# A change to a kernel

A Trainium2 kernel in raw Bass. Each change is traced through the code before it is run; then its result is given, and at the end why.

## The inputs

From the reference program:

~~~python
kernel_name = 'mk_seq_preln_d1_jaxref_r2_f092b4'
_drawn_inputs = setup_inputs
def setup_inputs(seed: int=0):
    np.random.seed(seed)
    _w = jnp.asarray
    def _L0_attn_setup():
        import jax, jax.numpy as jnp
        import numpy as np
        import math
        B, L, D, N = (8, 2048, 512, 16)
        key = jax.random.key(seed)
        k1, k2, k3, k4, k5, k6 = jax.random.split(key, 6)
        return {'x': jax.random.normal(k1, (B, L, D), dtype=jnp.float32), 'delta': jax.random.normal(k2, (D, N, 1), dtype=jnp.float32), 'alpha': jax.random.normal(k3, (D, N, 1), dtype=jnp.float32), 'beta': jax.random.normal(k4, (D, N, 1), dtype=jnp.float32), 'gamma': jax.random.normal(k5, (D, N), dtype=jnp.float32), 'omega': jax.random.normal(k6, (D,), dtype=jnp.float32)}
    _L0_attn_in = _L0_attn_setup()
    def _L0_ffn_setup():
        import jax, jax.numpy as jnp
        import numpy as np
        SL, BS, HS = (1024, 4, 512)
        FF = 2048
        E, RANK, TOPK = (8, 64, 2)
        key = jax.random.key(seed)
        ks = jax.random.split(key, 7)
        s = 0.02
        return {'x': jax.random.normal(ks[0], (SL, BS, HS), jnp.float32), 'expert_weights': jax.random.uniform(ks[1], (SL * BS, TOPK), jnp.float32), 'expert_indices': jax.random.randint(ks[2], (SL * BS, TOPK), 0, E).astype(jnp.int32), 'w1_A': jax.random.normal(ks[3], (E * RANK, HS), jnp.float32) * s, 'w1_B': jax.random.normal(ks[4], (E * RANK, FF), jnp.float32) * s, 'w2_A': jax.random.normal(ks[5], (E * RANK, FF), jnp.float32) * s, 'w2_B': jax.random.normal(ks[6], (E * RANK, HS), jnp.float32) * s}
    _L0_ffn_in = _L0_ffn_setup()
    _d = {'L0_attn_x': _L0_attn_in['x'], 'L0_attn_delta': _L0_attn_in['delta'], 'L0_attn_alpha': _L0_attn_in['alpha'], 'L0_attn_beta': _L0_attn_in['beta'], 'L0_attn_gamma': _L0_attn_in['gamma'], 'L0_attn_omega': _L0_attn_in['omega'], 'L0_ffn_expert_weights': _L0_ffn_in['expert_weights'], 'L0_ffn_expert_indices': _L0_ffn_in['expert_indices'], 'L0_ffn_w1_A': _L0_ffn_in['w1_A'], 'L0_ffn_w1_B': _L0_ffn_in['w1_B'], 'L0_ffn_w2_A': _L0_ffn_in['w2_A'], 'L0_ffn_w2_B': _L0_ffn_in['w2_B']}
    _x0 = _d['L0_attn_x']
    _d['L0_attn_x'] = jax.random.normal(jax.random.fold_in(jax.random.key(seed), 1), (8, 4096, 512), dtype=_x0.dtype)
    del _x0
    return _d
def setup_inputs(seed=0):
    import zlib
    import numpy as np
    out = dict(_drawn_inputs(seed))
    spreads = {}
    factors = {'L0_ffn_expert_weights': 8.0,
     'L0_ffn_w1_A': 8.0,
     'L0_ffn_w1_B': 8.0,
     'L0_ffn_w2_A': 8.0,
     'L0_ffn_w2_B': 8.0}
    for name, (base, spread) in spreads.items():
        noise = np.random.default_rng([zlib.crc32(name.encode()), seed]).standard_normal(out[name].shape)
        drawn = base * np.exp(spread * noise) if base else spread * noise
        out[name] = jnp.asarray(drawn.astype(out[name].dtype))
    for name, factor in factors.items():
        out[name] = (out[name] * factor).astype(out[name].dtype)
    return out
~~~

## The kernel

This version passes the check below. Parts that the changes do not touch are left out, as marked.

~~~python
from contextlib import ExitStack
import concourse.bass as bass
from concourse import mybir
F32 = mybir.dt.float32
I32 = mybir.dt.int32
ALU = mybir.AluOpType
ACT = mybir.ActivationFunctionType
AX_X = mybir.AxisListType.X
P = 128
FAR = 1e36
TINY = 1e-30
EPS = 1e-5
def wait(eng, sem, value):
    if isinstance(value, int) and value <= 0:
        return
    eng.wait_ge(sem, value)
# ... lines 17 to 20 left out
def hold(eng, sem, value, met):
    now(eng, value)
    eng.wait_ge(met, 1)
    wait(eng, sem, value)
def build(nc, x, delta, alpha, beta, gamma, omega, ew, ei, w1a, w1b, w2a, w2b, out, ei_experts=8):
    B, L, D = x.shape
    N = gamma.shape[1]
    CH = L // P
    HB = P // CH
    NH = B // HB
    DG = D // P
    R = B * CH
    UC = P // N
    NU = D // UC
    UT = P // UC
    KD = 2 * UC
    NK = D // KD
    SB = KD // 2
    BT = UT // 2
    NT = NH * DG
    NB = NT * BT
    QB = UC // 2
    CR = 2 * P
    LR = 4
    LBUF = 4
    TB = 4
    NL = P // LR
    LR2 = 4
    PIECES = 16
    PR = P // PIECES
    YP = CH // PR
    ZR = P // 4
    assert UC == 8 and NH == 2 and HB * NH == B and NL % LBUF == 0
    E = ei_experts
    RANK = w1a.shape[0] // E
    T = ei.shape[0]
    TK = ei.shape[1]
    FF = w1b.shape[1]
    ER = E * RANK
    KC = D // P
    FC = FF // P
    TT = T // P
    SQ = 4
    NSEND = TK * TT
    QT = 2 * P
    NQ = (T * TK + E * (QT - 1)) // QT
    NSC = NQ * QT // P
    SL = NQ * QT
# ... lines 69 to 75 left out
    o_rows = out.rearrange("b (c s) d -> s (b c) d", s=P)
    o_tok = out.rearrange("b l d -> (b l) d")
    ctx = ExitStack()
    with ctx:
        def sb(name, shape, dt=F32):
            return ctx.enter_context(nc.sbuf_tensor(name, shape, dt))
        def sem(name):
            return ctx.enter_context(nc.semaphore(name))
        taps_d = nc.dram_tensor("taps_d", [NK, SB, P + ZR, 2], F32).ap()
        decay_d = nc.dram_tensor("decay_d", [NK, P, N, KD], F32).ap()
        y_d = nc.dram_tensor("y_d", [T + 1, D], F32).ap()
# ... lines 87 to 92 left out
        cen = sb("cen", [P, 2, UC, P])
# ... lines 94 to 105 left out
        ident = sb("ident", [P, P])
        own = sb("own", [P, UC])
# ... lines 108 to 112 left out
        cen_row = cen[:].rearrange("p k d r -> p (k d r)")
        xn_row = xn[:].rearrange("p k d r -> p (k d r)")
        par = cen_row[0:NU, 0:8 * P].rearrange("p (a b) -> p a b", a=8)
        zero = xn_row[:, D + 2 * NQ * E:D + 2 * NQ * E + 4 * ZR].rearrange("p (a z) -> p a z", a=2)
        o = D + 2 * NQ * E + 4 * ZR
        slot_init = xn_row[0:NSC, o:o + 2 * P].rearrange("c (p w) -> c p w", w=2)
        assert o + 2 * P <= 2 * UC * P
# ... lines 120 to 134 stand in the diff
        o += LR2 * D
# ... lines 136 to 142 stand in the diff
        tok_x = wide[:].rearrange("p (k h d) -> p k h d", k=2, h=2)
        turned_taps = wide[0:SB // 2, :].rearrange("p (h k i d) -> p h k i d", h=TB, k=2, d=2)
        taps_in = wide[:].rearrange("p (s m) -> p s m", s=SB)
        w1bs = wb_row[:, KC * ER:].rearrange("p (k f) -> p k f", k=2)
        act_h = cen_row.rearrange("p (k f t) -> p k f t", k=2, t=QT)
        tok_t = xn_row[:, 0:KC * QT].rearrange("p (c t) -> p c t", c=KC)
        w2as = xn_row[:, KC * QT:KC * QT + FC * RANK].rearrange("p (f r) -> p f r", f=FC)
        w1as = dk[:, 0, :].rearrange("p (c r) -> p c r", c=KC)
        route_a = carry[:].rearrange("p k c -> p (k c)")[:, 4 * D:4 * D + QT]
        route_o = carry[:].rearrange("p k c -> p (k c)")[:, 0:4 * D].rearrange("p (k h d) -> p k h d", k=2, h=2)
        route_y = chunk_s[:, 0, :]
        assert 4 * D + QT <= 2 * (UC + 1) * P
        carry_row = carry[:].rearrange("p k c -> p (k c)")
        hot = carry_row[:, 0:3 * E * TT].rearrange("p (k e j) -> p k e j", k=3, e=E)
        o = 3 * E * TT
        rank_in = carry_row[:, o:o + E * TT].rearrange("p (e j) -> p e j", e=E)
        o += E * TT
        tmp_e = carry_row[:, o:o + E * TT].rearrange("p (e j) -> p e j", e=E)
        o += E * TT
        e_of = carry_row[:, o:o + E * TT].rearrange("p (e j) -> p e j", e=E)
        o += E * TT
# ... lines 164 to 189 left out
        pick_s = sb("pick_s", [P, 4], I32)
# ... lines 191 to 194 left out
        ps = ctx.enter_context(nc.psum_tensor("ps", [P, 8, 512], F32))
# ... lines 196 to 211 left out
        s_load2 = [sem(f"s_load2{k}") for k in range(LR2)]
        s_free2 = sem("s_free2")
# ... lines 214 to 220 left out
        s_xn = sem("s_xn")
# ... lines 222 to 225 left out
        s_ca = sem("s_ca")
        s_st = sem("s_st")
        s_pe = sem("s_pe")
# ... lines 229 to 235 stand in the diff
        s_rt = sem("s_rt")
        s_rp = sem("s_rp")
        s_slot0 = sem("s_slot0")
# ... lines 239 to 241 left out
        s_wl = sem("s_wl")
        s_wt = sem("s_wt")
        s_wc = sem("s_wc")
# ... lines 245 to 267 left out
        s_pk = sem("s_pk")
        s_s = [sem(f"s_s{k}") for k in range(4)]
        NCONST = 30
# ... lines 271 to 281 stand in the diff
            return xb_row[:, bass.ds(row, P), bass.ds(col, UC)]
        def over_tiles(eng, tile, after_rows=None):
            tile(0, 0, True, False)
            tile(1, 1, False, True)
            tile(2, 0, False, True)
            with eng.Fori(2, TT // 2 + 1) as p:
# ... lines 288 to 290 left out
                after_rows()
            with eng.Fori(TT // 2 + 1, (NQ - 1) // 2) as p:
                tile(p * 2 - 1, 1, False, False)
# ... lines 294 to 301 stand in the diff
            at = q if isinstance(q, int) else eng.snap(q)
            return eng.value_load(t_e[0:1, bass.ds(at, 1)], min_val=0, max_val=E - 1)
        def over_blocks(eng, g, step):
            step(g * NK, True, False)
            with eng.Fori(g * NK + 1, (g + 1) * NK - 1) as i:
# ... lines 307 to 313 stand in the diff
            def const(ins):
                nonlocal n
                n += 1
                ins.then_inc(s_const, 1)
                pool.wait_ge(s_const, n)
            const(pool.memset(om[:], 0.0))
            const(pool.memset(ident[:], 1.0))
            const(pool.affine_select(out=ident[:], in_=ident[:], compare_op=ALU.is_equal, fill=0.0,
                                     base=0, pattern=[[-1, P]], channel_multiplier=1))
            const(pool.memset(own[:], 1.0))
            const(pool.affine_select(out=own[:], in_=own[:], compare_op=ALU.is_ge, fill=0.0,
                                     base=0, pattern=[[-N, UC]], channel_multiplier=1))
            const(pool.affine_select(out=own[:], in_=own[:], compare_op=ALU.is_ge, fill=0.0,
                                     base=N - 1, pattern=[[N, UC]], channel_multiplier=-1))
# ... lines 328 to 333 left out
            const(pool.tensor_tensor(half[:], own[:, 0:2], own[:, 2:4], ALU.add))
            const(pool.tensor_tensor(half[:], half[:], own[:, 4:6], ALU.add))
# ... lines 336 to 362 left out
            def keep(n):
                pool.wait_ge(s_load[n % LBUF], 16 * (n // LBUF + 1))
                pool.tensor_copy(xb_row[:, n * LR:(n + 1) * LR, :], loadbuf[:, n % LBUF, :, 0:P]).then_inc(s_keep, 1)
            def send(c):
# ... lines 367 to 370 left out
                pool.indirect_dma_start(
                    out=slot_d, out_offset=bass.IndirectOffsetOnAxis(ap=pos_col[:, c:c + 1], axis=0),
                    in_=row_col[:, 2 * c:2 * c + 2], in_offset=None,
                    bounds_check=SL - 1, oob_is_err=False).then_inc(s_scat[c % SQ], 16)
# ... lines 375 to 383 left out
            assert NSEND - NK <= sent <= NSEND
            def place_decays(i):
                h = i % 2
                if not isinstance(i, int):
                    h = pool.snap(h)
                dst = near[:, bass.ds(h, 1)].rearrange("p h s z n -> p (h s) z n")[:, :, 0:3:2, :]
                src = dk[:, bass.ds(h, 1)].rearrange("p h (n s d) -> p (h s) d n", s=SB, d=2)
                wait(pool, s_loc, 2 * (i - 1))
                wait(pool, s_dk, 16 * (i + 1))
                pool.tensor_copy(dst, src).then_inc(s_wd, 1)
            def scatter(q, k):
                at = q * 2 if isinstance(q, int) else pool.snap(q * 2)
                for h in range(2):
                    wait(pool, s_s[2 * (1 - k) + h], 16 * ((q + 1) // 2))
                pool.tensor_copy(pick_s[:, 2 * k:2 * k + 2], slot_s[:, bass.ds(at, 2)]).then_inc(s_pk, 1)
                hold(pool, s_pk, q + 1, s_const)
# ... lines 400 to 408 stand in the diff
                        u = 2 * i + k
# ... lines 410 to 416 stand in the diff
                            scatter(NQ - 1, 0)
                        if k == 0:
                            place_decays(i)
# ... lines 420 to 424 left out
                if g == 0:
                    for i in range(NK):
                        centre(i, i == 0, i == NK - 1)
# ... lines 428 to 432 left out
            def gather(q, k):
                at = q * 2 if isinstance(q, int) else pool.snap(q * 2)
# ... lines 435 to 437 left out
                pool.tensor_copy(pick_g[:, 2 * k:2 * k + 2], slot_g[:, bass.ds(at, 2)]).then_inc(s_pg, 1)
                hold(pool, s_pg, q + 1, s_const)
                for h in range(2):
                    pool.indirect_dma_start(
                        out=tok_x[:, k, h, :], out_offset=None, in_=y_d,
                        in_offset=bass.IndirectOffsetOnAxis(ap=pick_g[:, 2 * k + h:2 * k + h + 1], axis=0),
                        bounds_check=T, oob_is_err=False).then_inc(s_g[2 * k + h], 16)
            def stage_up(q, e):
                col = pool.snap(e * RANK)
                wait(pool, s_a, q)
                pool.tensor_copy(w1as, w1at[:, :, bass.ds(col, RANK)]).then_inc(s_w1, 1)
            def stage_down(q, e, b):
                col = pool.snap(e * RANK)
                wait(pool, s_dn, 4 * (q - 1) + b + 1)
                dst = w2as.rearrange("p (h f) r -> p h f r", h=2)[:, :, 2 * b:2 * b + 2, :]
                src = w2at[:, :, bass.ds(col, RANK)].rearrange("p (h f) r -> p h f r", h=2)[:, :, 2 * b:2 * b + 2, :]
                pool.tensor_copy(dst, src).then_inc(s_w2, 1)
            def tile(q, k, first, rows):
                if is_in(q, NQ - 2):
                    gather(q + 2, k)
                if is_in(q, NQ - 1):
                    e = expert(pool, q + 1)
                    stage_up(q + 1, e)
                    stage_down(q + 1, e, 0)
                else:
                    pool.wait_ge(s_w1, NQ)
                    clear(0)
# ... lines 465 to 472 stand in the diff
                        stage_down(q + 1, e, b)
            pool.wait_ge(s_sf, 4)
            pool.wait_ge(s_first, 16 * YP * DG)
            pool.wait_ge(s_yz, 16)
# ... lines 477 to 487 stand in the diff
            pool.wait_ge(s_dn, 4 * NQ)
            pool.wait_ge(s_dv, 2 * DV_STATS)
            centres(1)
# ... lines 491 to 497 stand in the diff
                    r0, row, d0 = piece(g, t, j, per)
                    if stored is not None:
                        y_done, o_done = stored(j)
                        wait(sp, s_first, y_done)
                        wait(sp, s_out, o_done)
                    sp.dma_start(xb_row[:, bass.ds(r0, per), :], x_rows[:, bass.ds(row, per), bass.ds(d0, P)])\
                      .then_inc(s_x, 16)
            y_rows = y_d[0:T].rearrange("(c s) d -> s c d", s=P)
            def stored(g, t):
                def until(j):
                    if g == 1:
                        return 0, 16 * (PIECES - YP) * (DG - 1) + 16 * PIECES * (t - DG) + 16 * (j + 1)
                    if j < YP:
                        return 16 * YP * t + 16 * (j + 1), 0
                    return 0, 16 * (PIECES - YP) * t + 16 * (j + 1 - YP)
                return until
            def store_tile(g, t, pieces):
                for j in pieces:
                    r0, row, d0 = piece(g, t, j)
                    if g == 0 and j < YP:
                        sp.dma_start(y_rows[:, j * PR:(j + 1) * PR, bass.ds(d0, P)],
                                     xb_row[:, bass.ds(r0, PR), :]).then_inc(s_first, 16)
                    else:
                        sp.dma_start(o_rows[:, bass.ds(row, PR), bass.ds(d0, P)],
                                     xb_row[:, bass.ds(r0, PR), :]).then_inc(s_out, 16)
            for j, a in enumerate((delta, alpha, beta)):
                sp.dma_start(par[:, j, :], a.rearrange("(u d) n o -> u (d n o)", d=UC)).then_inc(s_par, 16)
            sp.dma_start(par[:, 3, :], gamma.rearrange("(u d) n -> u (d n)", d=UC)).then_inc(s_par, 16)
# ... lines 526 to 533 left out
            sp.dma_start(y_d[T:T + 1].rearrange("a (p z) -> (a p) z", z=4 * ZR),
                         zero[0:D // (4 * ZR)].rearrange("p a z -> p (a z)")).then_inc(s_yz, 16)
            sp.dma_start(taps_d.rearrange("k s i d -> (k s) i d")[:, P:P + ZR, :]
                         .rearrange("(a p) i d -> p a (i d)", p=P), zero).then_inc(s_tab, 16)
            with sp.Fori(1, NL // LBUF) as q:
                for k in range(LBUF):
                    at = sp.snap(q * (LBUF * LR) + k * LR)
# ... lines 541 to 544 left out
                    sp.dma_start(loadbuf[:, k], x_rows[:, bass.ds(at, LR), :])\
# ... lines 546 to 548 left out
            for k in range(TB):
                sp.wait_ge(s_tapd[k], 16 * (NK // TB))
            sp.wait_ge(s_dec, 16 * NK)
            def load_weights(i, h):
                kb = i % NK if isinstance(i, int) else sp.snap(i % NK)
                row = taps_d[bass.ds(kb, 1)].rearrange("k s i d -> k (s i d)")
                dec = decay_d[bass.ds(kb, 1)].rearrange("k s n d -> (k s) (n d)")
                turned, placed = 2 * (i - 1), i - 1
                kept = 16 * i
                now(sp, turned, placed, kept)
                wait(sp, s_rev, turned)
                src = bass.AP(row.tensor, row.offset, [[2, ZR], [2 * (P + ZR), SB], [1, 2 * P]])
                sp.dma_start(taps_in[h * ZR:(h + 1) * ZR], src).then_inc(s_w[h], 16)
# ... lines 562 to 569 stand in the diff
                        load_weights(t * BT + b + 1, (b + 1) % 2)
                    if b == 1 and not first:
                        wait(sp, s_ev, UT * t)
                    for j in range(2 * PIECES * (b - 1) // (BT - 1), 2 * PIECES * b // (BT - 1)):
                        if first and 0 <= j < PIECES:
                            load_tile(g, t + 1, [j])
                        elif not first and 0 <= j < PIECES:
# ... lines 577 to 588 stand in the diff
                    load_weights(0, 0)
                tile(g, t0, True, False)
                with sp.Fori(t0 + 1, t0 + DG - 1) as t:
# ... lines 592 to 597 stand in the diff
            sp.wait_ge(s_ev, UT * DG)
            store_tile(0, DG - 1, range(YP))
            def up_load(q, k):
                row = sp.snap(expert(sp, q) * RANK)
                wait(sp, s_up, 4 * (q - 1))
# ... lines 603 to 632 stand in the diff
            sp.wait_ge(s_a, NQ)
            load_weights(NK, 0)
            load_weights(NK + 1, 1)
            sp.wait_ge(s_dv, 2 * DV_STATS)
            sp.wait_ge(s_wo, 2 * NQ)
            tiles(1)
            sp.wait_ge(s_ev, UT * NT)
            store_tile(1, NT - 1, range(PIECES))
            for k in range(2):
# ... lines 642 to 648 stand in the diff
            act.wait_ge(s_par, 64)
            act.activation(par[:, 4, :], par[:, 0, :], ACT.Sigmoid).then_inc(s_prep, 1)
            act.activation(par[:, 5, :], par[:, 1, :], ACT.Sigmoid).then_inc(s_prep, 1)
            act.wait_ge(s_prep, 4)
# ... lines 653 to 660 left out
            def table_copied(i):
# ... lines 662 to 664 left out
                act.activation(turned_taps[:, i % TB].rearrange("p k i d -> p k d i"),
                               ps[0:SB // 2, 4 * h, :].rearrange("p (k d i) -> p k d i", k=2, d=2), ACT.Copy)
                act.activation(decays[:, i].rearrange("p n d -> p d n"),
                               ps[:, 4 * h + 1, 0:2 * P].rearrange("p (d n) -> p d n", n=N), ACT.Copy).then_inc(s_cp, 1)
# ... lines 669 to 689 left out
            def steps(i, h, first, final):
                for k in range(2):
# ... lines 692 to 700 left out
                    act.activation(shift_s[:, k, :, 1:CH],
                                   ps[:, QB * k, 2 * P:3 * P]
                                   .rearrange("p (b c) -> p b c", b=HB)[:, :, 0:CH - 1],
                                   ACT.Copy, scale=coef[:, bass.ds(col, 1)]).then_inc(s_sh, 1)
# ... lines 705 to 712 left out
            def reverse(i, k, h):
                dst = wb[:, h, k * QB:(k + 1) * QB]
                src = taps_in[h * ZR:(h + 1) * ZR, k * QB:(k + 1) * QB].rearrange("p s (m d) -> p s d m", d=2)[:, :, :, ::-1]
                wait(act, s_w[h], 16 * (i // 2 + 1))
                wait(act, s_loc, 2 * (i - 1))
                act.activation(dst[0:ZR], src, ACT.Copy)
                act.activation(dst[ZR:2 * ZR, :, :, ZR:P], src[:, :, :, 0:P - ZR], ACT.Copy).then_inc(s_rev, 1)
            def lower(i, k, h):
                taps = wb[:, h, k * QB:(k + 1) * QB]
                wait(act, s_rev, 2 * i + k + 1)
                act.activation(taps[2 * ZR:P, :, :, 2 * ZR:P], taps[0:2 * ZR, :, :, 0:2 * ZR], ACT.Copy)\
                   .then_inc(s_low, 1)
            def reversed_first(g):
                if g == 1:
                    act.wait_ge(s_wz, 2)
                for k in range(2):
                    reverse(g * NK, k, 0)
                lower(g * NK, 0, 0)
            def over_parities(g):
                steps(g * NK, 0, True, False)
                with act.Fori(g * NK // 2, (g + 1) * NK // 2 - 1) as p:
                    steps(p * 2 + 1, 1, False, False)
                    steps(p * 2 + 2, 0, False, False)
                steps((g + 1) * NK - 1, 1, False, True)
# ... lines 737 to 748 stand in the diff
                    act.activation(tok_t[:, 2 * h:2 * h + 2, :].rearrange("p c t -> p (c t)"), ps[:, 6 + h, :],
                                   ACT.Copy)\
                       .then_inc(s_xt, 1)
            def deviation(q, k):
                wait(act, s_tv, 2 * q + 2)
# ... lines 754 to 764 stand in the diff
                for b in range(4):
                    wait(act, s_up, 4 * q + b + 1)
                    wait(act, s_dn, 4 * q + b - 1)
                    act.activation(act_h[:, b % 2].rearrange("p f t -> p (f t)"),
# ... lines 769 to 787 stand in the diff
            over_tiles(act, tile, lambda: deviations(1))
            reversed_first(1)
            for k in range(2):
                for h in range(2):
                    act.wait_ge(s_s[2 * k + h], 16 * ((NQ + 1 - k) // 2))
            over_parities(1)
        @block.vector
        def _(dve):
            stats1 = wb_row[:, KC * ER:KC * ER + 6 * P].rearrange("p (r f) -> p r f", f=6)
            def row_stats(q):
                for k in range(LBUF):
                    wait(dve, s_load[k], 16 * (q + 1))
                    for r in range(LR):
                        at = q * (LBUF * LR) + k * LR + r
                        if not isinstance(q, int):
                            at = dve.snap(at)
                        ins = dve.bn_stats(stats1[:, bass.ds(at, 1), :].rearrange("p a b -> p (a b)"),
                                           loadbuf[:, k, r, :])
                    ins.then_inc(s_free, 1)
            def row_stats_rest():
                with dve.Fori(1, NL // LBUF) as q:
                    row_stats(q)
                dve.wait_ge(s_free, NL)
# ... lines 811 to 818 stand in the diff
                    nonlocal n
                    n += 1
                    ins.then_inc(s_dv, 1)
# ... lines 822 to 824 left out
                chain(dve.tensor_tensor(m, st[:, 1, :], st[:, 4, :], ALU.add))
# ... lines 826 to 828 left out
                chain(dve.tensor_scalar(r, r, D / 4.0, None, ALU.mult))
                chain(dve.tensor_tensor(r, r, st[:, 2, :], ALU.add))
                chain(dve.tensor_tensor(r, r, st[:, 5, :], ALU.add))
                chain(dve.tensor_scalar(v, r, 1.0 / D, None, ALU.mult))
                dve.wait_ge(s_std, g + 1)
                chain(dve.reciprocal(r, r))
                assert n == (g + 1) * DV_STATS
# ... lines 836 to 838 left out
            dve.tensor_scalar(par[:, 6, :], par[:, 6, :], -1.0, 1.0, ALU.mult, ALU.add).then_inc(s_prep, 1)
# ... lines 840 to 847 left out
            dve.tensor_copy(rate[:], ps[:, 2, 0:NU]).then_inc(s_prep, 1)
            dve.tensor_copy(coef[:], ps[:, 2, NU:2 * NU]).then_inc(s_prep, 1)
            dve.wait_ge(s_const, NCONST)
            dve.wait_ge(s_prep, 11)
            dve.tensor_tensor(own_coef, own[:][:, None, :].to_broadcast([P, NU, UC]),
                              coef[:][:, :, None].to_broadcast([P, NU, UC]), ALU.mult).then_inc(s_own, 1)
            def routing():
                n = 0
                def rt(ins):
                    nonlocal n
                    n += 1
                    ins.then_inc(s_rt, 1)
# ... lines 860 to 896 left out
                rt(dve.tensor_tensor(rowf[:, 0, :, 1], rowf[:, 0, :, 1], small_w[:], ALU.add))
                rt(dve.tensor_scalar(flag[:], flag[:], float(NOWHERE), None, ALU.mult))
                rt(dve.tensor_tensor(posf[:, 1, :], posf[:, 1, :], flag[:], ALU.add))
                rt(dve.tensor_copy(posi[:], posf[:]))
                rt(dve.tensor_tensor(t_le, small[0:1, 3, :][:, None, :].to_broadcast([1, NQ, E]), t_of,
                                     ALU.is_le))
                rt(dve.tensor_reduce(t_ef[:], t_le, AX_X, ALU.add))
                rt(dve.tensor_scalar(t_ef[:], t_ef[:], float(E - 1), None, ALU.min))
                rt(dve.tensor_copy(t_e[:], t_ef[:]))
                assert n == NROUTE, n
# ... lines 907 to 912 left out
            def stage(g, i, k):
                u = 2 * i + k
                wait(dve, s_loc, u - 1)
                wait(dve, s_cen, u + 1)
# ... lines 917 to 925 stand in the diff
                                  .rearrange("p b (d r) -> p r b d", d=2), ALU.add).then_inc(s_ev, 1)
            def steps(g, i, first, final):
                for k in range(2):
                    u = 2 * i + k
                    if not (final and k == 1):
                        stage(g, i if k == 0 else i + 1, 1 - k)
                    wait(dve, s_sh, u + 1)
                    wait(dve, s_ca, u + 1)
                    wait(dve, s_pe, QB * (u - 1))
                    dve.tensor_tensor_scan(state[:, k, :], carry[:, k, CR:CR + P],
# ... lines 936 to 944 stand in the diff
            dve.wait_ge(s_sf, 1)
            dve.tensor_copy(slot_s[:], ps[:, 4, 0:NSC]).then_inc(s_sf, 1)
            dve.tensor_scalar(slot_g[:], ps[:, 4, 0:NSC], float(T), None, ALU.min).then_inc(s_sf, 1)
            dve.tensor_copy(slot_w[:], ps[:, 4, NSC:2 * NSC]).then_inc(s_sf, 1)
            dve.wait_ge(s_sf, 4)
            def token_stats(q, k):
                for h in range(2):
                    wait(dve, s_g[2 * k + h], 16 * (q // 2 + 1))
                    dve.bn_stats(tstat[:, k, h, :], tok_x[:, k, h, :]).then_inc(s_ch, 1)
# ... lines 954 to 964 left out
            def rank_in_half(q):
                wait(dve, s_a, q + 1)
                for h in range(2):
                    for m in range(2):
                        dve.tensor_copy(route_a[m * RANK:(m + 1) * RANK, h * P:(h + 1) * P],
                                        ps[h * RANK:(h + 1) * RANK, 5, 0:P]).then_inc(s_at, 1)
            def rank_out(q):
                wait(dve, s_dn, 4 * (q + 1))
                dve.tensor_copy(route_y, ps[:, 4, 0:P]).then_inc(s_yt, 1)
            def weigh(q, k, h):
                col = 2 * q + h
                col = col if isinstance(col, int) else dve.snap(col)
                wait(dve, s_s[2 * k + h], 16 * (q // 2))
                wait(dve, s_wo, 2 * (q + 1))
                dve.tensor_scalar(route_o[:, k, h, :], ps[:, 6 + h, :], slot_w[:, bass.ds(col, 1)], None, ALU.mult)\
                   .then_inc(s_ys, 1)
            def stage_out(q):
                col = dve.snap(expert(dve, q) * D)
                wait(dve, s_wo, 2 * q)
                dve.tensor_copy(w2bs, w2bd[:, bass.ds(col, D)]).then_inc(s_w3, 1)
            def tile(q, k, first, rows):
                if not first:
                    rank_out(q - 1)
                if is_in(q, NQ - 1):
# ... lines 989 to 994 left out
                if is_in(q, NQ - 2):
                    token_stats(q + 2, k)
                if first:
                    dve.wait_ge(s_w2b, 32)
                    stage_out(0)
# ... lines 1000 to 1017 stand in the diff
            stage(1, NK, 0)
            for h in range(2):
                weigh(NQ - 1, 0, h)
            over_blocks(dve, 1, lambda i, first, final: steps(1, i, first, final))
        @block.tensor
        def _(pe):
            pe.wait_ge(s_prep, 9)
            pe.wait_ge(s_const, NCONST)
            pe.transpose(ps[:, 2, 0:NU], par[:, 7, :], ident[0:NU, 0:NU])
            pe.transpose(ps[:, 2, NU:2 * NU], par[:, 4, :], ident[0:NU, 0:NU]).then_inc(s_tr, 1)
            pe.wait_ge(s_rt, 13)
            pe.matmul(ps[:, 3, 0:E], tri, small[:, 0, :], start=True, stop=True)
            pe.matmul(ps[:, 3, E:2 * E], ones, small[:, 0, :], start=True, stop=True).then_inc(s_rp, 1)
            pe.wait_ge(s_om, 16)
            def table(i):
                h = i % 2
                wait(pe, s_cp, i - 1)
                o = ps[0:SB // 2, 4 * h, :].rearrange("p (k d i) -> p k d i", k=2, d=2)
# ... lines 1036 to 1043 left out
                for k in range(2):
                    ins = pe.transpose(ps[:, 4 * h + 1, k * P:(k + 1) * P], decay[:, 2 * h + k, :], ident[:])
                ins.then_inc(s_tap, 1)
# ... lines 1047 to 1049 left out
            pe.wait_ge(s_cp, NK)
            def chunk(i, k, h):
                u = 2 * i + k
                wait(pe, s_xn, u + 1)
                if k == 0:
                    wait(pe, s_wd, i + 1)
                wait(pe, s_ev, u - 1)
                for d in range(2):
                    for b in range(QB):
                        ins = pe.matmul(ps[b * 2 * N:(b + 1) * 2 * N, QB * k, 2 * P:3 * P],
# ... lines 1060 to 1062 left out
                ins.then_inc(s_cs, 1)
            def local(i, k, h):
                wait(pe, s_low, 2 * i + k + 1)
                for b in (1, 2, 3, 0):
                    if b == 0:
                        wait(pe, s_sh, 2 * i + k + 1)
                    for d in range(2):
                        ins = pe.matmul(ps[:, QB * k + b, d * P:(d + 1) * P], wb[:, h, k * QB + b, d, :],
                                        xn[:, k, 2 * b + d, :], start=(b > 0 and d == 0), stop=False,
                                        skip_group_check=True)
                ins.then_inc(s_loc, 1)
            def between(i, k):
                u = 2 * i + k
                wait(pe, s_st, u + 1)
                for d in range(2):
                    for b in range(QB):
                        rows = slice(b * 2 * N, (b + 1) * 2 * N)
                        ins = pe.matmul(ps[:, QB * k + b, d * P:(d + 1) * P], carry[rows, k, d * P:(d + 1) * P],
                                        state[rows, k, :], start=False, stop=True, skip_group_check=True)
                        if d == 1:
                            ins.then_inc(s_pe, 1)
            def steps(i, h, first):
                for k in range(2):
                    if isinstance(i, int) and i == NK and k == 1:
                        pe.wait_ge(s_ys, 2 * NQ)
# ... lines 1088 to 1091 left out
            def over_halves(g):
                steps(g * NK, 0, True)
                with pe.Fori(g * NK // 2, (g + 1) * NK // 2 - 1) as p:
                    steps(p * 2 + 1, 1, False)
                    steps(p * 2 + 2, 0, False)
# ... lines 1097 to 1118 stand in the diff
                wait(pe, s_ys, 2 * (q - 1))
                for c in range(KC):
                    for h in range(2):
                        o = (c % 2) * QT + h * P
                        ins = pe.transpose(ps[:, 6 + c // 2, o:o + P], tok_x[:, k, h, c * P:(c + 1) * P], ident[:])
                    if c % 2 == 1:
                        ins.then_inc(s_tt, 1)
            def rank(q):
                wait(pe, s_w1, q + 1)
                wait(pe, s_at, 4 * q)
                for c in range(KC):
                    if c % 2 == 0:
                        wait(pe, s_xt, 2 * q + c // 2 + 1)
                    for h in range(2):
                        ins = pe.matmul(ps[h * RANK:(h + 1) * RANK, 5, 0:P], w1as[:, c, :],
                                        tok_t[:, c, h * P:(h + 1) * P],
                                        start=(c == 0), stop=(c == KC - 1), skip_group_check=True)
                ins.then_inc(s_a, 1)
            def up(q, k, b):
# ... lines 1138 to 1141 left out
                for f in range(2):
                    for h in range(2):
                        half_rows = slice(h * RANK, (h + 1) * RANK)
                        c = 2 * b + f
                        ins = pe.matmul(ps[:, 2 * (b % 2) + h, f * QT:(f + 1) * QT],
                                        w1bs[half_rows, k, c * P:(c + 1) * P], route_a[half_rows, :],
                                        start=True, stop=True)
                ins.then_inc(s_up, 1)
            def down(q, b):
# ... lines 1151 to 1154 left out
                for f in range(4):
                    for h in range(2):
                        ins = pe.matmul(ps[h * RANK:(h + 1) * RANK, 4, 0:P],
# ... lines 1158 to 1160 left out
                ins.then_inc(s_dn, 1)
            def widen(q):
                wait(pe, s_yt, q + 1)
                wait(pe, s_w3, q + 1)
                for h in range(2):
                    rows = slice(h * RANK, (h + 1) * RANK)
# ... lines 1167 to 1208 left out
~~~

## The check

Each version is built for the chip and then run in the instruction-level simulator with its race detector on. The run must end, and the outputs must be finite and agree with the reference within bounds. A version can fail by a data race, a semaphore race, a deadlock, NaN or inf, wrong values, a read of memory that it has not written, or a refusal by the build. The simulator fills memory that was never written with NaN and refuses most reads of bytes that still belong to an earlier tile.

## Change 1, to the kernel above

~~~diff
--- before.py
+++ after.py
@@ -120,15 +120,11 @@
         loadbuf = xb[:, 1].rearrange("p a b -> p (a b)")[:, D * N:].rearrange("p (k r d) -> p k r d", k=LBUF, r=LR)
         decays = xb[:, 1].rearrange("p a b -> p (a b)")[:, 0:D * N].rearrange("p (k n d) -> p k n d", k=NK, n=N)
         xb_all = xb[:].rearrange("p h a b -> p (h a b)")
-        load1a = xb_all[:, 0:KC * D].rearrange("p (m d) -> p m d", m=KC)
-        o = KC * D
+        load1a = cen_row.rearrange("p (m d) -> p m d", m=KC)
+        w2at = xb_all[:, 0:FC * ER].rearrange("p (f r) -> p f r", f=FC)
+        o = FC * ER
         load2a = xb_all[:, o:o + KC * FF].rearrange("p (m f) -> p m f", m=KC)
-        o += KC * FF
-        assert o <= P * P
-        o = P * P
-        w2at = xb_all[:, o:o + FC * ER].rearrange("p (f r) -> p f r", f=FC)
-        o += FC * ER
-        w2at_end = o - P * P
+        assert o + KC * FF <= P * P and KC * D == 2 * UC * P
         w2bd = xb_all[:, o:o + E * D]
         o += E * D
         ring2 = xb_all[:, o:o + LR2 * D].rearrange("p (k d) -> p k d", k=LR2)
@@ -136,7 +132,7 @@
         stats2 = xb_all[:, o:o + 6 * P].rearrange("p (r f) -> p r f", f=6)
         o += 6 * P
         w2bs = xb_all[:, o:o + D]
-        assert o + D <= 2 * P * P
+        assert o + D <= P * P
         wb_row = wb[:].rearrange("p h s m d -> p (h s m d)")
         w1at = wb_row[:, 0:KC * ER].rearrange("p (c r) -> p c r", c=KC)
         assert KC * ER == SB * 2 * P and FF == SB * 2 * P
@@ -229,7 +225,7 @@
         s_ev = sem("s_ev")
         s_out = sem("s_out")
         s_first = sem("s_first")
-        s_outa = sem("s_outa")
+        s_wl1 = sem("s_wl1")
         s_outb = sem("s_outb")
         s_copy = sem("s_copy")
         s_idx = sem("s_idx")
@@ -271,11 +267,11 @@
         NROUTE = 47
         DV_STATS = 9
         block = ctx.enter_context(nc.Block())
-        def tile_half(i):
-            return (i // BT) % 2
+        def tile_half(g, i):
+            return (i // BT + g) % 2
         xb_row = xb[:].rearrange("p h a b -> p (h a) b")
-        def unit_view(eng, i, k):
-            row = tile_half(i) * P
+        def unit_view(eng, g, i, k):
+            row = tile_half(g, i) * P
             col = (i % BT) * KD + k * UC
             if not isinstance(i, int):
                 row, col = eng.snap(row), eng.snap(col)
@@ -294,8 +290,8 @@
                 tile(p * 2, 0, False, False)
             tile(NQ - 2, 1, False, False)
             tile(NQ - 1, 0, False, False)
-        def turn_bank(c):
-            return c % 4
+        def turn_bank(n):
+            return n % 4
         def is_in(q, n):
             return not isinstance(q, int) or q < n
         def expert(eng, q):
@@ -307,7 +303,7 @@
                 step(i, False, False)
             step((g + 1) * NK - 1, False, True)
         def tiles_in(i, g):
-            return (i // BT) * 16 * PIECES + g * 16 * (TT - PIECES)
+            return ((i - g * BT) // BT) * 16 * PIECES
         @block.gpsimd
         def _(pool):
             n = 0
@@ -400,9 +396,9 @@
                 for h in range(2):
                     hold(pool, s_ys, 2 * q + h + 1, s_const)
                     pool.indirect_dma_start(
-                        out=o_tok, out_offset=bass.IndirectOffsetOnAxis(ap=pick_s[:, 2 * k + h:2 * k + h + 1], axis=0),
+                        out=o_tok[0:T], out_offset=bass.IndirectOffsetOnAxis(ap=pick_s[:, 2 * k + h:2 * k + h + 1], axis=0),
                         in_=route_o[:, k, h, :], in_offset=None,
-                        bounds_check=B * L - 1, oob_is_err=True, compute_op=ALU.add).then_inc(s_s[2 * k + h], 16)
+                        bounds_check=T - 1, oob_is_err=False, compute_op=ALU.add).then_inc(s_s[2 * k + h], 16)
             def centres(g):
                 def centre(i, first, final):
                     for k in range(2):
@@ -410,7 +406,7 @@
                         if not (g == 0 and isinstance(i, int) and i < BT):
                             wait(pool, s_x, tiles_in(i, g))
                         wait(pool, s_xn, u - 1)
-                        pool.tensor_tensor(cen[:, k].rearrange("p d r -> p r d"), unit_view(pool, i, k),
+                        pool.tensor_tensor(cen[:, k].rearrange("p d r -> p r d"), unit_view(pool, g, i, k),
                                            mean[:, g * P:(g + 1) * P][:, :, None].to_broadcast([P, P, UC]),
                                            ALU.subtract).then_inc(s_cen, 1)
                         if g == 1 and first and k == 0:
@@ -465,8 +461,7 @@
                 if not first:
                     if isinstance(q, int) and q == 1:
                         pool.wait_ge(s_copy, 64)
-                        pool.wait_ge(s_outa, 16 * (PIECES // 2 - YP))
-                        pool.wait_ge(s_outb, 16 * (PIECES // 2))
+                        pool.wait_ge(s_outb, 16 * YP)
                     scatter(q - 1, 1 - k)
                 if is_in(q, NQ - 1):
                     for b in range(1, 4):
@@ -477,11 +472,11 @@
             gather(0, 0)
             gather(1, 1)
             e = expert(pool, 0)
-            pool.wait_ge(s_wc, KC)
-            stage_up(0, e)
-            pool.wait_ge(s_wc, KC + FC)
+            pool.wait_ge(s_wc, FC)
             for b in range(4):
                 stage_down(0, e, b)
+            pool.wait_ge(s_wc, FC + KC)
+            stage_up(0, e)
             over_tiles(pool, tile)
             pool.wait_ge(s_up, 4 * NQ)
             clear(1)
@@ -491,7 +486,7 @@
         @block.sync
         def _(sp):
             def piece(g, t, j, per=PR):
-                v = (t % 2) * P + j * per, g * P + j * per, (t % DG) * P
+                v = ((t + g) % 2) * P + j * per, g * P + j * per, (t % DG) * P
                 return [a if isinstance(a, int) else sp.snap(a) for a in v]
             def load_tile(g, t, pieces, stored=None, per=PR):
                 for j in pieces:
@@ -562,8 +557,6 @@
                 wait(sp, s_wd, placed)
                 wait(sp, s_dk, kept)
                 sp.dma_start(dk[:, h, :], dec).then_inc(s_dk, 16)
-            weights = [(load1a, w1a.rearrange("(m p) d -> p m d", p=P))]
-            weights += [(load2a[:, m, :], w2a[m * P:(m + 1) * P, :]) for m in range(KC)]
             def tile(g, t, first, final):
                 for b in range(BT):
                     if not (first and g == 1 and b == 0) and not (final and b == BT - 1):
@@ -577,12 +570,14 @@
                             store_tile(g, t - 1, [j])
                         elif PIECES <= j < 2 * PIECES and not first and not final:
                             load_tile(g, t + 1, [j - PIECES], stored(g, t - 1))
-                    if final and g == 0 and 4 <= b < 4 + len(weights):
-                        if b == 4:
+                    if final and g == 0 and b >= BT // 2:
+                        if b == BT // 2:
                             sp.wait_ge(s_out, 16 * (PIECES - YP) * t)
                             sp.wait_ge(s_first, 16 * YP * t)
-                        for dst, src in weights[2 * (b - 4):2 * (b - 3)]:
-                            sp.dma_start(dst, src).then_inc(s_wl, 16)
+                        j = b - BT // 2
+                        rows = slice(j * (T // 4), (j + 1) * (T // 4))
+                        sp.dma_start(load2a[:, j, :], w2a[j * P:(j + 1) * P, :]).then_inc(s_wl, 16)
+                        sp.dma_start(o_tok[rows, 0:t * P], y_d[rows, 0:t * P]).then_inc(s_copy, 16)
             def tiles(g):
                 t0 = g * DG
                 if g == 0:
@@ -592,6 +587,8 @@
                     tile(g, t, False, False)
                 tile(g, t0 + DG - 1, False, True)
             tiles(0)
+            sp.wait_ge(s_xn, 2 * NK)
+            sp.dma_start(load1a, w1a.rearrange("(m p) d -> p m d", p=P)).then_inc(s_wl1, 16)
             for k in range(SQ):
                 sp.wait_ge(s_scat[k], 16 * (NSEND // SQ))
             sp.dma_start(slots_l[:], slot_d.rearrange("(c p) w -> c p w", p=P)).then_inc(s_slots, 16)
@@ -603,30 +600,23 @@
                 for h in range(2):
                     sp.dma_start(w1bs[h * RANK:(h + 1) * RANK, k, :],
                                  w1b[bass.ds(row, RANK), h * (FF // 2):(h + 1) * (FF // 2)]).then_inc(s_wu[k], 16)
-            r0, d0 = ((DG - 1) % 2) * P, (DG - 1) * P
-            for j in range(YP, PIECES):
-                sp.dma_start(o_rows[:, j * PR:(j + 1) * PR, d0:d0 + P], xb_row[:, r0 + j * PR:r0 + (j + 1) * PR, :])\
-                  .then_inc(s_outa if j < PIECES // 2 else s_outb, 16)
-                if j == PIECES // 2 - 1:
-                    up_load(0, 0)
-                    up_load(1, 1)
-            assert w2at_end <= PIECES // 2 * PR * P
-            sp.wait_ge(s_outb, 16 * (PIECES // 2))
+            def store_last(j):
+                r0, row, d0 = piece(0, DG - 1, j)
+                sp.dma_start(o_rows[:, row:row + PR, d0:d0 + P], xb_row[:, r0:r0 + PR, :]).then_inc(s_outb, 16)
+            up_load(0, 0)
+            for j in range(YP):
+                store_last(j)
+            up_load(1, 1)
+            sp.wait_ge(s_wt, FC + KC)
             w2b_rows = w2b.rearrange("(e r) d -> r e d", r=RANK)
             for h in range(2):
                 sp.dma_start(w2bd[h * RANK:(h + 1) * RANK].rearrange("p (e d) -> p e d", e=E), w2b_rows)\
                   .then_inc(s_w2b, 16)
-            sp.wait_ge(s_first, 16 * YP * DG)
-            for j in range(4):
-                rows = slice(j * (T // 4), (j + 1) * (T // 4))
-                sp.dma_start(o_tok[rows, :], y_d[rows, :]).then_inc(s_copy, 16)
-            sp.wait_ge(s_wt, KC + FC)
-            load_tile(1, DG, [0, 1], per=P // TT)
-            with sp.Fori(1, TT // 2) as p:
-                for k in range(2):
-                    up_load(p * 2 + k, k)
-                    load_tile(1, DG, [p * 2 + k], per=P // TT)
-            with sp.Fori(TT // 2, (NQ - 1) // 2) as p:
+            for j in range(YP, PIECES):
+                up_load(2 + j - YP, j % 2)
+                sp.wait_ge(s_outb, 16 * j)
+                store_last(j)
+            with sp.Fori((2 + PIECES - YP) // 2, (NQ - 1) // 2) as p:
                 for k in range(2):
                     up_load(p * 2 + k, k)
             up_load(NQ - 1, 0)
@@ -642,7 +632,7 @@
                 for h in range(2):
                     sp.wait_ge(s_s[2 * k + h], 16 * ((NQ + 1 - k) // 2))
             sp.wait_ge(s_copy, 64)
-            sp.wait_ge(s_outa, 16 * (PIECES // 2 - YP))
+            sp.wait_ge(s_outb, 16 * PIECES)
             sp.wait_ge(s_out, 16 * (PIECES - YP) * (DG - 1) + 16 * PIECES * DG)
         @block.scalar
         def _(act):
@@ -737,12 +727,12 @@
             act.wait_ge(s_rt, NROUTE)
             reversed_first(0)
             over_parities(0)
-            def weights_out(c0, c1):
-                for c in range(c0, c1):
-                    dst = w1at[:, c, :] if c < KC else w2at[:, c - KC, :]
-                    act.wait_ge(s_wt, c + 1)
-                    act.activation(dst, ps[:, turn_bank(c), :], ACT.Copy).then_inc(s_wc, 1)
-            weights_out(0, KC)
+            def weights_out(n0, n1):
+                for n in range(n0, n1):
+                    dst = w2at[:, n, :] if n < FC else w1at[:, n - FC, :]
+                    act.wait_ge(s_wt, n + 1)
+                    act.activation(dst, ps[:, turn_bank(n), :], ACT.Copy).then_inc(s_wc, 1)
+            weights_out(0, FC + KC)
             def turned(q):
                 for h in range(2):
                     wait(act, s_tt, 2 * q + h + 1)
@@ -754,11 +744,12 @@
                 act.activation(tstd[:, k, :], tmean[:, k, :, 1], ACT.Sqrt, bias=eps[:, 0:1]).then_inc(s_ts, 1)
             def gelu_table():
                 act.activation(spare[:], eps[:], ACT.Gelu)
-            def load2(n, i):
+            def load2(n, i, pair):
                 at = P + n
                 if not isinstance(n, int):
                     at = act.snap(at)
-                wait(act, s_free2, n - LR2 + 1)
+                if i % 2 == 0:
+                    wait(act, s_free2, pair - 1)
                 act.dma_start(ring2[:, i], x_rows[:, bass.ds(at, 1), :].rearrange("s r d -> s (r d)"))\
                    .then_inc(s_load2[i], 16)
             def tile(q, k, first, rows):
@@ -769,19 +760,14 @@
                                    ps[:, 2 * (b % 2):2 * (b % 2) + 2, :].rearrange("p a t -> p (a t)"),
                                    ACT.Gelu).then_inc(s_ge, 1)
                     if rows and b in (1, 2):
-                        if isinstance(q, int) and q == 1 and b == 1:
-                            act.wait_ge(s_outb, 16 * (PIECES // 2))
                         for i in range(2 * b - 2, 2 * b):
-                            load2((q - 1) * LR2 + i, i)
+                            load2((q - 1) * LR2 + i, i, (q - 1) * 2 + i // 2)
                     if b == 2 and is_in(q, NQ - 1):
                         turned(q + 1)
                 if is_in(q, NQ - 2):
                     deviation(q + 2, k)
                     gelu_table()
-            act.wait_ge(s_outa, 16 * (PIECES // 2 - YP))
-            weights_out(KC, KC + FC // 2)
             deviation(0, 0)
-            weights_out(KC + FC // 2, KC + FC)
             turned(0)
             deviation(1, 1)
             gelu_table()
@@ -811,8 +797,17 @@
             def row_stats2(n, i):
                 at = n if isinstance(n, int) else dve.snap(n)
                 wait(dve, s_load2[i], 16 * (n // LR2 + 1))
-                dve.bn_stats(stats2[:, bass.ds(at, 1), :].rearrange("p a b -> p (a b)"),
-                             ring2[:, i, :]).then_inc(s_free2, 1)
+                dve.bn_stats(stats2[:, bass.ds(at, 1), :].rearrange("p a b -> p (a b)"), ring2[:, i, :])
+            def keep2(q, i):
+                at = P + (q - 1) * LR2 + i
+                if not isinstance(q, int):
+                    at = dve.snap(at)
+                if isinstance(q, int):
+                    dve.wait_ge(s_outb, 16 * YP)
+                else:
+                    dve.wait_ge(s_outb, 16 * ((q - 1) // 2 + 1))
+                dve.tensor_copy(xb_row[:, bass.ds(at, 2), :],
+                                ring2[:, i:i + 2, 0:P]).then_inc(s_free2, 1)
             def statistics(g, st_of):
                 n = g * DV_STATS
                 def chain(ins):
@@ -917,9 +912,9 @@
                 dve.tensor_tensor(xn[:, k], cen[:, k],
                                   rstd[:, g * P:(g + 1) * P][:, None, :].to_broadcast([P, UC, P]),
                                   ALU.mult).then_inc(s_xn, 1)
-            def add(i, k):
+            def add(g, i, k):
                 u = 2 * i + k
-                view = unit_view(dve, i, k)
+                view = unit_view(dve, g, i, k)
                 wait(dve, s_pe, QB * (u + 1))
                 view = view.rearrange("p r (b d) -> p r b d", d=2)
                 dve.tensor_tensor(view, view, ps[:, QB * k:QB * k + QB, 0:2 * P]
@@ -936,9 +931,9 @@
                                            shift_s[:, k].rearrange("p b c -> p (b c)"), 0.0,
                                            ALU.mult, ALU.add).then_inc(s_st, 1)
                     if not (first and k == 0):
-                        add(i if k == 1 else i - 1, 1 - k)
+                        add(g, i if k == 1 else i - 1, 1 - k)
                 if final:
-                    add(i, 1)
+                    add(g, i, 1)
             dve.wait_ge(s_keep, NL)
             stage(0, 0, 0)
             over_blocks(dve, 0, lambda i, first, final: steps(0, i, first, final))
@@ -1000,18 +995,20 @@
                 if rows:
                     for i in range(LR2 // 2):
                         row_stats2((q - 1) * LR2 + i, i)
+                    keep2(q, 0)
                 if is_in(q, NQ - 1):
                     rank_in_half(q + 1)
                 if rows:
                     for i in range(LR2 // 2, LR2):
                         row_stats2((q - 1) * LR2 + i, i)
+                    keep2(q, LR2 // 2)
             token_stats(0, 0)
             for h in range(2):
                 normal(0, 0, h)
             token_stats(1, 1)
             rank_in_half(0)
             def spread():
-                dve.wait_ge(s_free2, P)
+                dve.wait_ge(s_free2, P // 2)
                 statistics(1, stats2)
             over_tiles(dve, tile, spread)
             rank_out(NQ - 1)
@@ -1097,22 +1094,24 @@
                 steps((g + 1) * NK - 1, 1, False)
             over_halves(0)
             between(NK - 1, 1)
+            def turn_weights(n0, n1):
+                for n in range(n0, n1):
+                    wait(pe, s_wc, n - 3)
+                    for m in range(KC):
+                        src = load2a[:, m, n * P:(n + 1) * P] if n < FC \
+                            else load1a[:, m, (n - FC) * P:(n - FC + 1) * P]
+                        ins = pe.transpose(ps[:, turn_bank(n), m * P:(m + 1) * P], src, ident[:])
+                    ins.then_inc(s_wt, 1)
+            pe.wait_ge(s_ev, UT * DG - 1)
+            pe.wait_ge(s_wl, 16 * KC)
+            turn_weights(0, FC)
             pe.wait_ge(s_ev, UT * DG)
-            pe.wait_ge(s_wl, 16 * (1 + KC))
-            def turn_weights(c0, c1):
-                for c in range(c0, c1):
-                    wait(pe, s_wc, c - 3)
-                    for m in range(KC):
-                        src = load1a[:, m, c * P:(c + 1) * P] if c < KC \
-                            else load2a[:, m, (c - KC) * P:(c - KC + 1) * P]
-                        ins = pe.transpose(ps[:, turn_bank(c), m * P:(m + 1) * P], src, ident[:])
-                    ins.then_inc(s_wt, 1)
-            turn_weights(0, KC)
             pe.wait_ge(s_slots, 16)
             pe.transpose(ps[:, 4, 0:NSC], slots_l[:, :, 0], ident[0:NSC, 0:NSC])
             pe.transpose(ps[:, 4, NSC:2 * NSC], slots_l[:, :, 1], ident[0:NSC, 0:NSC]).then_inc(s_sf, 1)
-            turn_weights(KC, KC + FC)
-            pe.wait_ge(s_wc, KC + FC)
+            pe.wait_ge(s_wl1, 16)
+            turn_weights(FC, FC + KC)
+            pe.wait_ge(s_wc, FC + KC)
             pe.wait_ge(s_sf, 4)
             def turn(q, k):
                 wait(pe, s_tn, 2 * q + 2)
~~~

### Trace

1. The diff in order.
 - Views: `load1a` moves to `cen_row`, `w2at` to xb half 0, `load2a` behind it; `w2bd`, `ring2`, `stats2`, `w2bs` overlay `load2a`.
 - Semaphores: `s_outa` goes, `s_wl1` comes.
 - `tile_half`, `unit_view`, `piece`, `add` take g.
 - `tiles_in` loses its `g * 16 * (TT - PIECES)` term and subtracts `g * BT` from i.
 - Scatter targets `o_tok[0:T]`, out of bounds skipped.
 - Pool waits only `16 * YP` of `s_outb`, and does `stage_down` before `stage_up`.
 - SP: `load2a` loads go one per b in the final tile, and three quarters of the y copy move into it; `load1a` follows `s_xn`; the last stores spread between `up_load`s; the second x load of tile 4 goes.
 - ACT: one `weights_out`, `load2` paced by pairs.
 - DVE: `keep2` fills tile 4.
 - PE: the w2 turn starts one `s_ev` earlier.

2. Sizes. L=4096 gives CH=32, DG=4, NK=32, BT=8, UT=16, YP=4; T=4096, FC=16, KC=4, TT=32, NQ=39. In floats of half 0: `w2at` 0–8192, `load2a` 8192–16384, `w2bd` 8192–12288, `ring2` to 14336, `stats2` to 15104, `w2bs` to 15616. Both asserts hold (16384 and 2048 = 2048). No memory is added.

3. Which half holds what? g=0 tiles 0..3 sit in halves 0,1,0,1. Tile 4 with g=1 gives (4+1)%2 = 1, tile 5 gives 0. `unit_view` at i=32 gives (4+1)%2 = 1. `keep2` writes rows `P + (q - 1) * LR2 + i`, also half 1, from ring columns 0:P, which are tile 4's columns. The three agree.

4. Is `load2a` written while tile 2 is still read from half 0? In the final tile, t=3, the stores of tile 2 are issued at b=1..4: j is 0–3, 4–8, 9–12, 13–15. At b=4 they precede `sp.wait_ge(s_out, 16 * (PIECES - YP) * t)` = 576 = 36 stores, and `s_first` 192 = 12 stores. Both totals are exactly what has been issued, and the stores themselves waited for `s_ev` 48. The final tile loads no x into half 0. `w2at` is written later still, through `s_wl`, PE and `s_wt`.

5. The early y copy reads `y_d[rows, 0:t * P]`, columns 0–383. All twelve y stores of tiles 0..2 are covered by 192. Tile 3 goes to columns 384–511 of y_d for the gather, and to `o_rows` through `store_last`. Batch 0 is exactly rows 0..31 of the tile, pieces 0..3, which are the first 4096 tokens. Every column of the first T rows of out is thus written once before the adds.

6. Can the PE turn collide in PSUM at `pe.wait_ge(s_ev, UT * DG - 1)`? Count 63 means `add` for unit (31,0), which reads banks 0–3, has ended. The remaining `add` for (31,1) reads banks 4–7. `turn_bank(n)` is 0–3, and ACT's printed shift read of bank 0 preceded the scan through `s_sh`. The bank 4 transposes for slots wait for 64. The Trainium skill lets different banks be used at the same time, so no conflict appears here.

7. `load1a` in `cen`: SP waits `s_xn` 64, all 64 stages of g=0, so every read of `cen` has ended. PE waits `s_wl1`. The next writer is ACT's `act_h`, after `weights_out` has waited for `s_wt` 20. `par` was consumed at the start. Lines that might alias `cen` elsewhere are left out.

8. Overlays of `load2a`. `w2bd` is loaded after `sp.wait_ge(s_wt, FC + KC)`. ACT's first `load2` follows its own wait for `s_wt` 20. `stats2` is first written after `s_load2`, `w2bs` after `s_w2b`. Each chain passes the last transpose.

9. `keep2` against the stores from half 1. q=1 and q=2 are ints and wait 64. q=3 waits 16*2 = 32, already exceeded. q=9 writes rows 32–35, piece 4, and waits 80. q=32 writes rows 124–127, piece 15, and waits 256. Pieces from 4 on are issued one at a time after `sp.wait_ge(s_outb, 16 * j)`, so an 80 can only mean five complete pieces. The 64 likewise comes only from the first four. The y stores of rows 0–31 also read this half; DVE has passed `s_g`, whose gathers follow pool's `s_first` 256.

10. Ring slots. At q=2, i=0 the pair is 2 and ACT waits for 1, the completion of pair 0 in slots 0 and 1. Pair 3 waits for 2. q=1 waits for nothing. `bn_stats` lost its increment, but `keep2` comes after it on the same queue; the skill calls the VectorE queue strict FIFO, and the printed `row_stats` signals one `bn_stats` in four. `s_free2` ends at 32 * 2 = 64 = `P // 2`.

11. Does anything hang? DVE tile q needs piece (q-1)//2. SP issues piece j after `up_load(j - 2)`, which waits for `s_up` 4*(j-3), that is up(j-4). For q=31 that is up(11), far in the past. `up_load(0)` and `(1)` wait for nothing printed. The python loop gives q=2..13 with k = j%2 = q%2, then Fori 7..18 gives 14..37, then 38. ACT's pair 3 at q=2 waits for `keep2(1, 2)`, which follows `rank_in_half(2)`; its `turned(2)` was issued in ACT's tile 1. No cycle. SP's `s_wt` 20 wait needs only PE and ACT.

12. Scatter. Padding slots at or above T are skipped now rather than receiving zeros, so the dropped wait for pieces 4..15 guards nothing: those stores write rows past T. The first scatter waits `s_copy` 64 and `s_outb` 64. The operand starts at offset 0 and has T rows, matching `T - 1`.

13. `tiles_in`: g=1, i=32 gives 768, the total of tiles 1..3, as tile 4 no longer touches `s_x`. i=40 gives 1024, tile 5's loads; i=56 gives 1536. Tile 4's data reaches pool through `s_dv` 18, which follows `s_free2` 64. Tile 5 into half 0 waits for `s_dv` and `s_wo` 78, past all uses of `w2bd`, `w2bs`, `w2at` and `stats2`. Tile 6 reuses half 1 after tile 4's stores through `stored(g, t - 1)`.

14. Pool's new order: `s_wc` 16 means the transposes of w2 are done, so PE has left `xn`; `w2as` may be written. `stage_down(0, e, 3)` waits for 0, skipped. `stage_up` waits for 20. Sums over the same values, so results do not shift.

15. Weighing. No printed place fails. The riskiest new access is `keep2` writing half 1 under the last stores, closed by `dve.wait_ge(s_outb, 16 * ((q - 1) // 2 + 1))` with the serial `sp.wait_ge(s_outb, 16 * j)`. What remains is a hidden alias of `cen` or a builder limit on the unrolled `up_load`s. The forecast is a pass.

Verdict before the run: it passes the check (chance of passing: 83 in 100).

### Result

The version passed the check. It also gave the right result on a Trainium2 chip.

## Why change 1 passed

A near version failed with a semaphore race:

~~~text
SemaphoreRace: PE (I-6830) waits for semaphore $158 s_wl >= 64, which can be met by SP (I-2464) (incremented it to 48), SP (I-2466) (incremented it to 64) and also by SP (I-2466) (incremented it to 64), SP (I-2469) (incremented it to 80): on hardware the wait may pass after either.
~~~

From that version to this one (the hunks that bear on the fault; 4 others are left out):

~~~diff
--- before.py
+++ after.py
@@ -226,4 +226,5 @@
         s_out = sem("s_out")
         s_first = sem("s_first")
+        s_wl1 = sem("s_wl1")
         s_outb = sem("s_outb")
         s_copy = sem("s_copy")
@@ -588,5 +589,5 @@
             tiles(0)
             sp.wait_ge(s_xn, 2 * NK)
-            sp.dma_start(load1a, w1a.rearrange("(m p) d -> p m d", p=P)).then_inc(s_wl, 16)
+            sp.dma_start(load1a, w1a.rearrange("(m p) d -> p m d", p=P)).then_inc(s_wl1, 16)
             for k in range(SQ):
                 sp.wait_ge(s_scat[k], 16 * (NSEND // SQ))
@@ -614,4 +615,5 @@
             for j in range(YP, PIECES):
                 up_load(2 + j - YP, j % 2)
+                sp.wait_ge(s_outb, 16 * j)
                 store_last(j)
             with sp.Fori((2 + PIECES - YP) // 2, (NQ - 1) // 2) as p:
@@ -1105,5 +1110,5 @@
             pe.transpose(ps[:, 4, 0:NSC], slots_l[:, :, 0], ident[0:NSC, 0:NSC])
             pe.transpose(ps[:, 4, NSC:2 * NSC], slots_l[:, :, 1], ident[0:NSC, 0:NSC]).then_inc(s_sf, 1)
-            pe.wait_ge(s_wl, 16 * (KC + 1))
+            pe.wait_ge(s_wl1, 16)
             turn_weights(FC, FC + KC)
             pe.wait_ge(s_wc, FC + KC)
~~~

The place most likely to break was the count that releases `turn_weights(0, FC)`. PE waits `pe.wait_ge(s_wl, 16 * KC)`, 64, meant as the four `load2a` DMAs. In the near version the `load1a` DMA also incremented `s_wl`. SP issues it after `sp.wait_ge(s_xn, 2 * NK)`, and no printed line makes it follow PE's wait or the four `load2a` increments which that wait counts. Five DMAs could then feed a count of 64.

The message shows this: the wait "can be met by" I-2464 and I-2466, or by I-2466 and I-2469, which reaches 80. I-2469 is likely the `load1a` DMA. The Trainium skill's page on DMA says that when DMAs in flight share a semaphore, a later one's early engine completions can fill the count before an earlier one has landed. PE could then transpose part of `load2a` too early. The near version was not run on a chip as far as is shown.

Here `load1a` increments `s_wl1`, and `pe.wait_ge(s_wl1, 16)` precedes `turn_weights(FC, FC + KC)`. Only the four `load2a` DMAs reach `s_wl`, so 64 means all of them. The deciding rule comes from the message and that skill page.

`sp.wait_ge(s_outb, 16 * j)` likewise keeps each later store out of an earlier `s_outb` count; its absence alone was not run.

The trace in hindsight. The forecast was right. Step 9 closed the counted stores properly: the q=9 wait of 80 can come only from five complete pieces, because each later piece is issued after `sp.wait_ge(s_outb, 16 * j)`. The actual near fault was never asked about: step 7 records "PE waits `s_wl1`" without testing who else could meet the 64 on `s_wl`. Step 12's "rather than receiving zeros" rests on slot initialisation that is left out, and step 7 names its alias doubt as resting on left-out lines. The pass settles both of step 15's doubts for these inputs: no hidden alias of `cen` showed, and the builder accepted the unrolled `up_load` calls.

To carry over. When a change adds a DMA, or moves one to where it can be in flight with others, list every increment of its semaphore and check that no later DMA can meet a wait counted for earlier ones; if one can, for example give it its own semaphore, or order its issue after the wait or after the earlier count is reached.
